# A change to a kernel

A Trainium2 kernel in raw Bass. Each change is traced through the code before it is run; then its result is given, and at the end why.

## The inputs

From the reference program:

~~~python
kernel_name = 'mk_xattn_ffn_d1_seqx_r8_81d914'
~~~

The reference program's inputs, by name, type and shape:

~~~text
x: float32 [8, 56, 128]
ctx_1024: float32 [8, 1500, 128]
mask_BxS_ik0: int32 [8, 56]
L0_xattn_Wq: float32 [128, 1024]
L0_xattn_Wkv: float32 [128, 2048]
L0_xattn_Wout: float32 [1024, 128]
L0_xattn_bout: float32 [128]
L0_ffn_w1: float32 [8, 128, 512]
L0_ffn_b1: float32 [8, 512]
L0_ffn_w2: float32 [8, 512, 128]
L0_ffn_b2: float32 [8, 128]
~~~

## The kernel

This version passes the check below. Parts that the changes do not touch are left out, as marked.

~~~python
from contextlib import ExitStack
import concourse.bass as bass
from concourse import mybir
F32 = mybir.dt.float32
F32R = mybir.dt.float32r
I32 = mybir.dt.int32
ALU = mybir.AluOpType
ACT = mybir.ActivationFunctionType
AX = mybir.AxisListType
HEADS = 16
DIM_HEAD = 64
SCALE = DIM_HEAD ** -0.5
MASK_NEG = 1000000.0
LN_EPS = 1e-5
GELU_CUBIC = 0.044715
GELU_SLOPE = 2.0 * (2.0 / 3.141592653589793) ** 0.5
P = 128
class Batch:
    def __init__(self, i, off):
        self.i, self.off, self.parity = i, off, off % 2
    def at(self, c, k):
        if self.i is None:
            return c * self.off + k
        return self.i * (2 * c) + (c * self.off + k)
    def later(self, n):
        return Batch(self.i, self.off + n)
    def pick(self, t):
        return t[:, self.off, :] if self.i is None else t[:, bass.ds(self.at(1, 0), 1), :].rearrange("p a q -> p (a q)")
class Tally:
    def __init__(self, per_round, rounds):
        self.per_round, self.rounds, self.n, self.i, self.start = per_round, rounds, 0, None, 0
    def enter(self, i):
        self.i, self.start = i, self.n
    def leave(self):
        assert self.n - self.start == self.per_round, (self.n - self.start, self.per_round)
        self.i, self.n = None, self.start + self.per_round * self.rounds
    def value(self, n=None):
        n = self.n if n is None else n
        return n if self.i is None else self.i * self.per_round + n
    def add(self):
        self.n += 1
        return self.value()
def wait(eng, sem, value):
    if not isinstance(value, int) or value > 0:
        eng.wait_ge(sem, value)
def xattn_ffn(nc, x_pairs, ctx, ctx_t, mask_q, wq_t, wk_t, wv_t, w_out, b_out, w1, b1_t, w2, b2, out):
    B, N, D = out.shape
    M = ctx.shape[1]
    E, _, FF = w1.shape
    TM = 12
    MT = M // TM
    Q = HEADS * N
    QT = Q // P
    CH = Q // 2
    KM = 3
    MC = M // KM
    PAIRS = B // 2
    ROUNDS = PAIRS - 1
    FT = FF // P
    HP = HEADS // 2
    TOK = 64
    RING = 3
    assert D == P and MT * TM == M and QT * P == Q and MC * KM == M and E == B and TM % RING == 0
    CTXT_LO_AT, QK_LO_AT, CTX_LO_AT = [2, 6, 7], [2, 3], [7, 8, 9]
    REFINE_AT, ATT_N_AT, CTX_HI_AT, Z_AT = (3, 3), (4, 3), (3, 2), (6, 2)
    QK_HI_AT = (0, 0)
    CTXT_HI_AT = [(0, 1), (0, 2), (1, 0)]
    MAX_AT = [
# ... lines 69 to 73 left out
    SUM_AT, Y_AT, ZT_AT, HID_AT, OUT_AT = (3, 0), (5, 2), (7, 2), (8, 1), (11, 2)
    SUM_DRAINED = (3, 2)
    FOLD_AT = [(3, 0), (3, 1), (3, 2), (4, 0)]
    SHIFT_AT = (0, 1)
    SEEDED = TM - 2
    assert all(len(m) == QT * KM and SHIFT_AT < m[0] for m in MAX_AT)
    FIRST_JOBS = 2 + 2 * QT * KM + 2 + 4
    ROUND_JOBS = 2 * (QT * KM + 2 + 2) + 4
    with ExitStack() as stack:
        def sb(name, shape, dt=F32):
            return stack.enter_context(nc.sbuf_tensor(name, shape, dt))
        def sem(name):
            return stack.enter_context(nc.semaphore(name))
        ctx_raw = sb("ctx_raw", [P, TM, D])
        ctxt_raw = sb("ctxt_raw", [P, M])
        ctx_hi = sb("ctx_hi", [P, 2, TM, D], F32R)
        ctx_lo = sb("ctx_lo", [P, 2, TM, D], F32R)
        ctxt_hi = sb("ctxt_hi", [P, 2, M], F32R)
        ctxt_lo = sb("ctxt_lo", [P, 2, M], F32R)
        qk = sb("qk", [P, B, Q])
        qk_hi = sb("qk_hi", [P, 2, Q], F32R)
        qk_lo = sb("qk_lo", [P, 2, Q], F32R)
        ex = sb("ex", [P, RING, Q])
        ex_hi = sb("ex_hi", [P, RING, Q], F32R)
        ex_lo = sb("ex_lo", [P, RING, Q], F32R)
        ex_sum = sb("ex_sum", [P, 2, Q])
        shift_diag = sb("shift_diag", [P, QT, P], F32R)
        shift_row = sb("shift_row", [P, Q])
# ... lines 102 to 140 left out
        ps_s = stack.enter_context(nc.psum_tensor("ps_s", [P, 2, 2, 512], F32))
        ps_a = stack.enter_context(nc.psum_tensor("ps_a", [P, 2, 512], F32))
        ps_x = stack.enter_context(nc.psum_tensor("ps_x", [P, 2, 512], F32))
        x_in, wvo_in, small_in = sem("x_in"), sem("wvo_in"), sem("small_in")
        wqk_in = [sem("wqk_in_first_half"), sem("wqk_in_second_half")]
        ctxt_in, ctx_in, ffn_in, out_stored = sem("ctxt_in"), sem("ctx_in"), sem("ffn_in"), sem("out_stored")
        const_step, ident_ready = sem("const_step"), sem("ident_ready")
        fold_filled, fold_drained = sem("fold_filled"), sem("fold_drained")
        later_filled, later_drained = sem("later_filled"), sem("later_drained")
        xn_ready, qk_filled, qk_drained = sem("xn_ready"), sem("qk_filled"), sem("qk_drained")
        ctxt_hi_ready, ctxt_lo_ready = sem("ctxt_hi_ready"), sem("ctxt_lo_ready")
        ctx_hi_ready, ctx_lo_ready = sem("ctx_hi_ready"), sem("ctx_lo_ready")
        qk_hi_ready, qk_lo_ready = sem("qk_hi_ready"), sem("qk_lo_ready")
        shift_ready, seeded = sem("shift_ready"), sem("seeded")
        scores_ready, ex_ready, ex_hi_ready, ex_lo_ready = sem("scores_ready"), sem("ex_ready"), sem("ex_hi_ready"), sem("ex_lo_ready")
        ex_summed, pv_done, att_ready = sem("ex_summed"), sem("pv_done"), sem("att_ready")
        job_ready, job_free = sem("job_ready"), sem("job_free")
        inv_ready, att_n_ready = sem("inv_ready"), sem("att_n_ready")
# ... lines 159 to 162 left out
        block = stack.enter_context(nc.Block())
        def half(t):
            return t.rearrange("p (c q) -> p c q", c=2)
        def folded_heads(w, n):
            return w[:, :, :].rearrange("p (j r) d -> p r j d", r=2)[:, n % 2, 4 * (n // 2):4 * (n // 2) + 4, :]
        def tokens_of(first, end):
            return xn_t[:, first:end, :].rearrange("p i (e n) -> p (i e) n", e=2)[:, :, 0:N]
        def later_bank(h):
            return ps_a[:, h % 2, 0:(B - 2) * N].rearrange("p (b n) -> p b n", n=N)
        def new_jobs():
            return Tally(ROUND_JOBS, ROUNDS)
        @block.sync
        def _(sp):
            sp.dma_start(x_tok[:, :, :], x_pairs).then_inc(x_in, 16)
            for half_in, j in zip(wqk_in, (0, HP // 2)):
                for w, w_t in enumerate((wq_t, wk_t)):
                    sp.dma_start(wqk_raw[:, w, j:j + HP // 2], w_t[:, j:j + HP // 2]).then_inc(half_in, 16)
            def load_batch(b):
                n = b.at(1, 0)
                wait(sp, ctxt_lo_ready, b.at(KM, 0))
                sp.dma_start(ctxt_raw[:, :], ctx_t[bass.ds(n, 1), :, :].rearrange("a d m -> d (a m)")).then_inc(ctxt_in, 16)
                wait(sp, ctx_lo_ready, b.at(KM, 0))
                sp.dma_start(ctx_raw[0:MT, :, :], ctx[bass.ds(n, 1), :, :].rearrange("a (t p) d -> p (a t) d", t=TM)).then_inc(ctx_in, 16)
            def load_experts(i):
                sp.dma_start(w1_sb[:, :, :], w1[bass.ds(i * 2, 2), :, :].rearrange("e d f -> d e f")).then_inc(ffn_in, 16)
                for e in range(2):
                    sp.dma_start(w2_sb[:, e, :, :], w2[bass.ds(i * 2 + e, 1), :, :].rearrange("a (t p) d -> p (a t) d", p=P)).then_inc(ffn_in, 16)
            def store_batch(i, e):
                sp.dma_start(out[bass.ds(i * 2 + e, 1), :, :].rearrange("a n d -> (a n) d"),
                             out_sb[TOK * e:TOK * e + N, :]).then_inc(out_stored, 16)
            def store_pair(i, drained):
                sp.wait_ge(job_free, drained)
                for e in range(2):
                    store_batch(i, e)
                sp.wait_ge(out_stored, i * 32 + 32)
            load_batch(Batch(None, 0))
            sp.dma_start(mask_sb[:, :], mask_q).then_inc(small_in, 16)
            sp.dma_start(b1_sb[:, :], b1_t).then_inc(small_in, 16)
            sp.dma_start(b2_sb[:, :, :], b2).then_inc(small_in, 16)
            sp.dma_start(bout_sb[:, :], b_out).then_inc(small_in, 16)
            sp.dma_start(wvo_raw[:, 0], wv_t).then_inc(wvo_in, 16)
            sp.dma_start(wvo_raw[:, 1], w_out).then_inc(wvo_in, 16)
            load_experts(0)
            load_batch(Batch(None, 1))
# ... lines 207 to 220 left out
        def _(pe):
            jobs = new_jobs()
            def job():
                wait(pe, job_free, jobs.value(jobs.n - 1))
                bank = jobs.n % 2
                jobs.add()
                return ps_x[:, bank, :]
            def fold(bank, raw, n):
                j0, r = 4 * (n // 2), n % 2
                for j in range(j0, j0 + 4):
                    mm = nc.tensor.matmul(bank[:, (j - j0) * P:(j - j0 + 1) * P],
                                          raw[64 * r:64 * r + 64, 0, j, :], raw[64 * r:64 * r + 64, 1, j, :],
                                          start=True, stop=True)
                return mm
            def fold_qk(n):
                wait(pe, fold_drained, n - 1)
                pe.wait_ge(wqk_in[n // 2], 32)
                fold(ps_a[:, n % 2, :], wqk_raw, n).then_inc(fold_filled, 1)
            def fold_vo_job(n):
                bank = job()
                if n == 0:
                    pe.wait_ge(wvo_in, 32)
                fold(bank, wvo_raw, n).then_inc(job_ready, 1)
            def queries(bank, j):
                for k in range(4):
                    mm = nc.tensor.matmul(bank[:, k * 2 * N:(k + 1) * 2 * N].rearrange("p (b n) -> p b n", n=N),
                                          w_qk[:, 4 * j + k, :], tokens_of(0, 1), start=True, stop=True)
                mm.then_inc(qk_filled, 1)
            def later_queries(h):
                wait(pe, later_drained, h - 1)
                nc.tensor.matmul(later_bank(h), w_qk[:, h, :], tokens_of(1, PAIRS), start=True, stop=True).then_inc(later_filled, 1)
            def scores(b, t, between):
                u = b.parity
                seed = t >= 2
                if seed:
                    pe.wait_ge(seeded, b.at(SEEDED, t - 1))
                else:
                    wait(pe, ex_hi_ready, b.at(TM, t - 1))
                if t == 0:
                    if b.i is None and b.off == 0:
                        pe.wait_ge(qk_drained, HEADS // 4)
                    pe.wait_ge(ctxt_lo_ready, b.at(KM, KM))
                    pe.wait_ge(qk_lo_ready, b.at(2, 2))
                rows = slice(t * MT, (t + 1) * MT)
# ... lines 265 to 272 left out
                if not seed:
                    pe.wait_ge(shift_ready, b.at(1, 1))
                    for c in range(2):
                        mm = shift_rows(dst[c], MT, c, start=False)
                mm.then_inc(scores_ready, 1)
            def shift_rows(dst, rows, c, start):
                diag = shift_diag[:, :, :].rearrange("p t q -> p (t q)")
                return nc.tensor.matmul(dst, ones_r[:, 0:rows], diag[:, c * CH:(c + 1) * CH], start=start, stop=True)
            def probs_ctx(b, t, between=None):
                u = b.parity
                pe.wait_ge(ex_lo_ready, b.at(TM, t + 1))
                if t == 0:
                    pe.wait_ge(ctx_lo_ready, b.at(KM, KM))
                    wait(pe, att_ready, b.at(1, 0))
                    if b.i is None and b.off == 0:
                        pe.wait_ge(later_drained, HEADS)
                terms = [(ctx_hi, ex_hi), (ctx_hi, ex_lo), (ctx_lo, ex_hi)]
                for n, (a, e) in enumerate(terms):
                    if n == 2 and between is not None:
                        between()
                    for c in range(2):
                        mm = nc.tensor.matmul(ps_a[:, c, 0:CH], a[0:MT, u, t, :], e[0:MT, t % RING, c * CH:(c + 1) * CH],
                                              start=(t == 0 and n == 0), stop=(t == TM - 1 and n == 2))
                mm.then_inc(pv_done, 1)
            def max_job(b, k, t):
                bank = job()
                u = b.parity
                nc.tensor.matmul(bank[:, 0:MC], qk_hi[:, u, t * P:(t + 1) * P], ctxt_hi[:, u, k * MC:(k + 1) * MC],
                                 start=True, stop=True).then_inc(job_ready, 1)
            def sum_jobs(b):
                pe.wait_ge(ex_summed, b.at(TM - 1, TM - 1))
                for c in range(2):
                    nc.tensor.matmul(job()[:, 0:CH], ones[0:MT, :], ex_sum[0:MT, b.parity, c * CH:(c + 1) * CH],
                                     start=True, stop=True).then_inc(job_ready, 1)
            def y_job(pair):
                bank = job()
                for h in range(HEADS):
                    if h == 0:
                        pe.wait_ge(att_n_ready, 1 + (pair.at_pair(1, 2) if pair.half is None else B - 1 + pair.half))
                    if h == HP and pair.half == 1:
                        pe.wait_ge(att_n_ready, 1 + B + 1)
                    mm = nc.tensor.matmul(bank[pair.tokens(), 0:D], att_n[:, h, pair.tokens()], w_vo[:, h, :],
                                          start=(h == 0), stop=(h == HEADS - 1))
                mm.then_inc(job_ready, 1)
            zt_drained = [None]
            def zt_job(pair):
                bank = job()
                pe.wait_ge(z_ready, pair.at_pair(1))
                tokens = pair.tokens()
                nc.tensor.transpose(bank[:, tokens], z[tokens, :], ident[tokens, tokens]).then_inc(job_ready, 1)
                zt_drained[0] = jobs.value()
            def hidden_job(pair):
                bank = job()
                pe.wait_ge(job_free, zt_drained[0])
                pe.wait_ge(ffn_in, pair.at_pair(1, 48))
                for e in pair.experts():
                    for f in range(FT):
                        g = e * FT + f
                        mm = nc.tensor.matmul(bank[:, g * TOK:(g + 1) * TOK], w1_sb[:, e, f * P:(f + 1) * P],
                                              z_t[:, e * TOK:(e + 1) * TOK], start=True, stop=True)
                mm.then_inc(job_ready, 1)
            def out_job(pair):
                bank = job()
                pe.wait_ge(gelu_ready, pair.at_pair(1))
                for e in pair.experts():
                    for f in range(FT):
                        mm = nc.tensor.matmul(bank[e * TOK:(e + 1) * TOK, 0:D], hid[:, e * FT + f, :], w2_sb[:, e, f, :],
                                              start=(f == 0), stop=(f == FT - 1))
                mm.then_inc(job_ready, 1)
            def iteration(b, prepare=True, pair=None):
                def jobs_at(at):
                    if at == SHIFT_AT:
                        for c in range(2):
                            shift_rows(job()[:, 0:CH], P, c, start=True).then_inc(job_ready, 1)
                    if b.off == 0 and at in FOLD_AT:
                        fold_vo_job(FOLD_AT.index(at))
                    if b.off > 0 and at == SUM_AT:
                        sum_jobs(b.later(-1))
                    if prepare and at in MAX_AT[b.parity]:
                        k, t = divmod(MAX_AT[b.parity].index(at), QT)
                        if t == 0:
                            pe.wait_ge(ctxt_hi_ready, b.later(1).at(KM, k + 1))
                        if (k, t) == (0, 0):
                            pe.wait_ge(qk_hi_ready, b.later(1).at(1, 0))
                        max_job(b.later(1), k, t)
                    if pair is not None:
                        for place, do in ((Y_AT, y_job), (ZT_AT, zt_job), (HID_AT, hidden_job), (OUT_AT, out_job)):
                            if at == place:
                                do(pair)
                for t in range(TM):
                    scores(b, t, lambda: jobs_at((t, 0)))
                    jobs_at((t, 1))
                    if t >= 2:
                        probs_ctx(b, t - 2, lambda: jobs_at((t, 2)))
                    elif b.off > 0:
                        probs_ctx(b.later(-1), TM - 2 + t, lambda: jobs_at((t, 2)))
                    else:
                        jobs_at((t, 2))
            def xnt_job(first, end, step):
                bank = job()
                pe.wait_ge(xn_ready, step)
                for i in range(first, end):
                    mm = nc.tensor.transpose(bank[:, (i - first) * P:(i - first + 1) * P], xn_tok[:, i, :], ident[:, :])
                mm.then_inc(job_ready, 1)
            def keep_clock(n):
                for _ in range(n):
                    nc.tensor.matmul(ps_s[:, 1, 1, 0:P], ones[:, :], ones[:, :], start=True, stop=True)
# ... lines 380 to 388 left out
            def next_max():
                nonlocal maxima
                t, k = divmod(maxima, KM)
                pe.wait_ge(qk_drained, -(-(t + 1) * P // (4 * N)))
                pe.wait_ge(ctxt_hi_ready, k + 1)
                max_job(first, k, t)
                maxima += 1
            def first_queries(j):
                if j % 2 == 0:
                    pe.wait_ge(fold_drained, j + 2)
                queries(ps_s[:, j // 2, j % 2, :], j)
# ... lines 400 to 435 left out
        def _(act):
            jobs = new_jobs()
            steps = Tally(2 * 2 + 1 + 1, ROUNDS)
            def exponentials(b, t):
                slot = t % RING
                src = ps_s[0:MT, t % 2, :, 0:CH]
                act.wait_ge(scores_ready, b.at(TM, t + 1))
                wait(act, ex_lo_ready, b.at(TM, t - RING + 1))
                wait(act, ex_summed, b.at(TM - 1, max(t - RING, 1)) if t >= RING else b.at(TM - 1, t - RING + 1))
                nc.scalar.activation(half(ex[0:MT, slot, :]), src, ACT.Exp, scale=SCALE).then_inc(ex_ready, 1)
                wait(act, pv_done, b.at(TM, t - RING + 1))
                nc.scalar.activation(half(ex_hi[0:MT, slot, :]), src, ACT.Exp, scale=SCALE).then_inc(ex_hi_ready, 1)
            def seed(b, t):
                act.wait_ge(ex_hi_ready, b.at(TM, t - 1))
                if t == 2:
                    act.wait_ge(job_free, jobs.value())
                nc.scalar.copy(ps_s[0:MT, t % 2, :, 0:CH], half(shift_row[0:MT, :])).then_inc(seeded, 1)
            def ctx_hi_chunk(b, k):
                act.wait_ge(ctx_in, b.at(16, 16))
                tiles = slice(k * TM // KM, (k + 1) * TM // KM)
                nc.scalar.copy(ctx_hi[0:MT, b.parity, tiles, :], ctx_raw[0:MT, tiles, :]).then_inc(ctx_hi_ready, 1)
            def att_out(b):
                act.wait_ge(pv_done, b.at(TM, TM))
                act.wait_ge(att_n_ready, b.at(1, 1))
                nc.scalar.copy(half(att[:, :]), ps_a[:, :, 0:CH]).then_inc(att_ready, 1)
            def inverse_sums(b):
                act.wait_ge(att_n_ready, b.at(1, 1))
                logs = []
                def logarithm(c):
                    n = jobs.n
                    jobs.add()
                    act.wait_ge(job_ready, jobs.value(n + 1))
                    nc.scalar.activation(log_sum[:, c * CH:(c + 1) * CH], ps_x[:, n % 2, 0:CH], ACT.Ln).then_inc(act_step, 1)
                    logs.append(steps.add())
                def inverse(c):
                    cols = slice(c * CH, (c + 1) * CH)
                    act.wait_ge(act_step, logs[c])
                    nc.scalar.activation(inv_sum[:, cols], log_sum[:, cols], ACT.Exp, scale=-1.0).then_inc(inv_ready, 1)
                logarithm(0)
                if b.off == B - 1:
# ... lines 476 to 481 left out
            def inverse_std(rows, first, end, value):
                act.wait_ge(var_ready, value)
                nc.scalar.activation(logv[rows, first:end], veps[rows, first:end], ACT.Ln).then_inc(act_step, 1)
                act.wait_ge(act_step, steps.add())
                nc.scalar.activation(rstd0[rows, first:end], logv[rows, first:end], ACT.Exp, scale=-0.5).then_inc(rstd_ready, 1)
            def gelu_exp(pair):
                act.wait_ge(gelu_in_ready, pair.at_pair(1))
                g = pair.tokens(2 * FT)
                nc.scalar.activation(hid_e[:, g, :], hid_u[:, g, :], ACT.Exp, scale=-GELU_SLOPE).then_inc(gelu_exp_ready, 1)
            def gelu_sigmoid(pair):
                act.wait_ge(gelu_capped, pair.at_pair(1))
                g = pair.tokens(2 * FT)
                nc.scalar.activation(hid_e[:, g, :], hid_u[:, g, :], ACT.Ln, bias=1.0).then_inc(act_step, 1)
                act.wait_ge(act_step, steps.add())
                nc.scalar.activation(hid_u[:, g, :], hid_e[:, g, :], ACT.Exp, scale=-1.0).then_inc(sigmoid_ready, 1)
            def iteration(b, prepare=True, pair=None):
                for t in range(TM):
                    if t == 0:
                        jobs.n += 2
                    if t == SUM_AT[0] and b.off > 0:
                        jobs.n += sum(at < SUM_AT for at in MAX_AT[b.parity]) if prepare else 0
                        inverse_sums(b.later(-1))
                        jobs.n += sum(at > SUM_AT for at in MAX_AT[b.parity]) if prepare else 0
                        jobs.n += 4 if pair is not None else 0
                    if pair is not None:
                        if t == Y_AT[0] + 1:
                            inverse_std(pair.tokens(), 0, 1, pair.at_pair(3))
                        if t == HID_AT[0] + 2:
                            gelu_exp(pair)
                        if t == HID_AT[0] + 3:
                            gelu_sigmoid(pair)
                    exponentials(b, t)
                    if t == 1 and b.off > 0:
                        att_out(b.later(-1))
                    if t + 2 < TM:
                        seed(b, t + 2)
            def drain_fold(n):
                act.wait_ge(fold_filled, n + 1)
                nc.scalar.copy(folded_heads(w_qk, n), ps_a[:, n % 2, :].rearrange("p (j d) -> p j d", d=P)).then_inc(fold_drained, 1)
            def drain_queries(j):
                act.wait_ge(qk_filled, j + 1)
                src = ps_s[:, j // 2, j % 2, 0:8 * N].rearrange("p (k e n) -> p k e n", k=4, e=2)
                cols = slice(j * 4 * N, (j + 1) * 4 * N)
                nc.scalar.copy(qk_hi[:, 0, cols].rearrange("p (k n) -> p k n", n=N), src[:, :, 0, :])
                nc.scalar.copy(qk[:, 0:2, cols].rearrange("p e (k n) -> p k e n", n=N), src).then_inc(qk_drained, 1)
            def drain_later_queries(h):
                act.wait_ge(later_filled, h + 1)
                nc.scalar.copy(qk[:, 2:B, h * N:(h + 1) * N], later_bank(h)).then_inc(later_drained, 1)
            nc.scalar.preload_act_table_set("natural_log_exp_and_others")
            inverse_std(slice(0, P), 0, 1, 1)
# ... lines 532 to 539 left out
            drain_queries(3)
            for h in range(HEADS):
                drain_later_queries(h)
                if h % 3 == 2 and h // 3 < KM:
                    ctx_hi_chunk(Batch(None, 0), h // 3)
            jobs.n = 2 + QT * KM
            iteration(Batch(None, 0))
            jobs.n = FIRST_JOBS
# ... lines 548 to 563 left out
        def _(dve):
# ... lines 565 to 567 left out
            def step(ins):
                ins.then_inc(vec_step, 1)
                dve.wait_ge(vec_step, steps.add())
            def filled():
                n = jobs.n
                dve.wait_ge(job_ready, jobs.value(n + 1))
                jobs.add()
                return ps_x[:, n % 2, :]
            def lo_part(b, t):
                slot = t % RING
                dve.wait_ge(ex_hi_ready, b.at(TM, t + 1))
                wait(dve, pv_done, b.at(TM, t - RING + 1))
                nc.vector.tensor_tensor(ex_lo[0:MT, slot, :], ex[0:MT, slot, :], ex_hi[0:MT, slot, :].bitcast(F32),
                                        ALU.subtract).then_inc(ex_lo_ready, 1)
            def max_part(k, t):
                nc.vector.tensor_reduce(chunk_max[:, k, t:t + 1], filled()[:, 0:MC], AX.X, ALU.max).then_inc(job_free, 1)
            def shifts(b):
                dve.wait_ge(job_free, jobs.value())
                step(nc.vector.tensor_reduce(row_max[:, 0, :], chunk_max[:, :, :].rearrange("p k t -> p t k"), AX.X, ALU.max))
                pen = negpen[:, b.off * QT:(b.off + 1) * QT] if b.i is None else negpen[:, bass.ds(b.at(QT, 0), QT)]
                step(nc.vector.scalar_tensor_tensor(out=row_max[:, 1, :], in0=row_max[:, 0, :], scalar=SCALE, in1=pen,
                                                    op0=ALU.mult, op1=ALU.add))
                step(nc.vector.scalar_tensor_tensor(out=row_max[:, 2, :], in0=row_max[:, 1, :], scalar=-1.0, in1=pen,
                                                    op0=ALU.mult, op1=ALU.add))
                nc.vector.tensor_tensor(shift_diag[:, :, :],
                                        ident8[:, :].unsqueeze(1).to_broadcast([P, QT, P]),
                                        row_max[:, 2, :].unsqueeze(2).to_broadcast([P, QT, P]), ALU.mult).then_inc(shift_ready, 1)
            def ctxt_hi_chunk(b, k):
                dve.wait_ge(ctxt_in, b.at(16, 16))
                nc.vector.tensor_copy(ctxt_hi[:, b.parity, k * MC:(k + 1) * MC], ctxt_raw[:, k * MC:(k + 1) * MC]).then_inc(ctxt_hi_ready, 1)
            def ctx_hi_chunk(b, k):
                dve.wait_ge(ctx_in, b.at(16, 16))
                tiles = slice(k * TM // KM, (k + 1) * TM // KM)
                nc.vector.tensor_copy(ctx_hi[0:MT, b.parity, tiles, :], ctx_raw[0:MT, tiles, :]).then_inc(ctx_hi_ready, 1)
            def qk_hi_part(b):
                wait(dve, scores_ready, b.at(TM, -TM))
                nc.vector.tensor_copy(qk_hi[:, b.parity, :], b.pick(qk)).then_inc(qk_hi_ready, 1)
            def drain_sum(b, c):
                bank = filled()
                cols = slice(c * CH, (c + 1) * CH)
                dve.wait_ge(inv_ready, b.at(2, c + 1))
                nc.vector.tensor_tensor(log_sum[:, cols], bank[:, 0:CH], inv_sum[:, cols], ALU.mult).then_inc(job_free, 1)
                drained[0] = jobs.value()
            def refine_inverse(first=0, end=HEADS):
                cols = slice(first * N, end * N)
                dve.wait_ge(job_free, drained[0])
                step(nc.vector.scalar_tensor_tensor(out=inv_sum[:, cols], in0=log_sum[:, cols], scalar=2.0, in1=inv_sum[:, cols],
                                                    op0=ALU.subtract, op1=ALU.mult, reverse0=True))
            def normalise_att(b, first=0, end=HEADS):
                cols = slice(first * N, end * N)
                dve.wait_ge(att_ready, b.at(1, 1))
                nc.vector.tensor_tensor(att_n[:, first:end, TOK * b.parity:TOK * b.parity + N],
                                        att[:, cols].rearrange("p (h n) -> p h n", n=N),
                                        inv_sum[:, cols].rearrange("p (h n) -> p h n", n=N), ALU.mult).then_inc(att_n_ready, 1)
            def refine_rstd(rows, first, end, value):
                c = slice(first, end)
                dve.wait_ge(rstd_ready, value)
                step(nc.vector.tensor_tensor(corr[rows, c], veps[rows, c], rstd0[rows, c], ALU.mult))
                step(nc.vector.tensor_tensor(rstd[rows, c], corr[rows, c], rstd0[rows, c], ALU.mult))
                step(nc.vector.tensor_scalar(corr[rows, c], rstd[rows, c], -0.5, 1.5, ALU.mult, ALU.add))
                step(nc.vector.tensor_tensor(rstd[rows, c], corr[rows, c], rstd0[rows, c], ALU.mult))
            def residual(pair):
                r = pair.tokens()
                bank = filled()
                nc.vector.tensor_tensor(x1[r, :], bank[r, 0:D], pair.pick(x_tok)[r], ALU.add).then_inc(job_free, 1)
                dve.wait_ge(job_free, jobs.value())
                step(nc.vector.bn_stats(stats[r, 0, :], x1[r, :]))
                nc.vector.tensor_tensor(x2[r, :], x1[r, :], pair.pick(b2_sb)[r], ALU.add)
                step(nc.vector.bn_aggr(meanvar[r, 0, :], stats[r, 0, :]))
                nc.vector.tensor_scalar(veps[r, 0:1], meanvar[r, 0, 1:2], LN_EPS, None, ALU.add).then_inc(var_ready, 1)
            def normalise(pair):
                r = pair.tokens()
                refine_rstd(r, 0, 1, pair.at_pair(3))
                nc.vector.tensor_scalar(z[r, :], x1[r, :], meanvar[r, 0, 0:1], rstd[r, 0:1], ALU.subtract, ALU.mult).then_inc(z_ready, 1)
            def z_transposed(pair):
                r = pair.tokens()
                nc.vector.tensor_copy(z_t[:, r], filled()[:, r]).then_inc(job_free, 1)
            def hidden(pair):
                bank = filled().rearrange("p (g n) -> p g n", n=TOK)
                n = 2 * FT
                g = pair.tokens(n)
                b1 = b1_sb[:, pair.off * n:(pair.off + 1) * n] if pair.i is None else b1_sb[:, bass.ds(pair.i * n, n)]
                nc.vector.tensor_tensor(hid[:, g, :], bank[:, g, :], b1.unsqueeze(2).to_broadcast([P, n, TOK])[:, g, :],
                                        ALU.add).then_inc(job_free, 1)
                dve.wait_ge(job_free, jobs.value())
                step(nc.vector.scalar_tensor_tensor(out=hid_e[:, g, :], in0=hid[:, g, :], scalar=GELU_CUBIC, in1=hid[:, g, :],
                                                    op0=ALU.mult, op1=ALU.mult))
                nc.vector.scalar_tensor_tensor(out=hid_u[:, g, :], in0=hid_e[:, g, :], scalar=1.0, in1=hid[:, g, :],
                                               op0=ALU.add, op1=ALU.mult).then_inc(gelu_in_ready, 1)
            def gelu_cap(pair):
                dve.wait_ge(gelu_exp_ready, pair.at_pair(1))
                g = pair.tokens(2 * FT)
                nc.vector.tensor_scalar(hid_u[:, g, :], hid_e[:, g, :], 2.0 ** 63, None, ALU.min).then_inc(gelu_capped, 1)
            def gelu(pair):
                dve.wait_ge(sigmoid_ready, pair.at_pair(1))
                g = pair.tokens(2 * FT)
                nc.vector.tensor_tensor(hid[:, g, :], hid[:, g, :], hid_u[:, g, :], ALU.mult).then_inc(gelu_ready, 1)
            def output(pair):
                r = pair.tokens()
                nc.vector.tensor_tensor(out_sb[r, :], filled()[r, 0:D], x2[r, :], ALU.add).then_inc(job_free, 1)
            def folded(n):
                nc.vector.tensor_copy(folded_heads(w_vo, n), filled().rearrange("p (j d) -> p j d", d=P)).then_inc(job_free, 1)
            def xn_transposed(first, end):
                nc.vector.tensor_copy(xn_t[:, first:end, :].rearrange("p i n -> p (i n)"),
                                      filled()[:, 0:(end - first) * P]).then_inc(job_free, 1)
            def iteration(b, prepare=True, pair=None):
                def drain(at):
                    if at == SHIFT_AT:
                        wait(dve, seeded, b.at(SEEDED, 0))
                        for c in range(2):
                            nc.vector.tensor_copy(shift_row[:, c * CH:(c + 1) * CH], filled()[:, 0:CH]).then_inc(job_free, 1)
                    if b.off == 0 and at in FOLD_AT:
                        folded(FOLD_AT.index(at))
                    if b.off > 0 and at == SUM_DRAINED:
                        for c in range(2):
                            drain_sum(b.later(-1), c)
                    if prepare and at in MAX_AT[b.parity]:
                        max_part(*divmod(MAX_AT[b.parity].index(at), QT))
                    if pair is not None:
                        if at == Y_AT:
                            residual(pair)
                        if at == ZT_AT:
                            z_transposed(pair)
                        if at == HID_AT:
                            hidden(pair)
                        if at == OUT_AT:
                            output(pair)
                def between(at):
                    if prepare and at == QK_HI_AT:
                        qk_hi_part(b.later(1))
                    if prepare and at in CTXT_HI_AT:
                        ctxt_hi_chunk(b.later(1), CTXT_HI_AT.index(at))
                    if b.off > 0 and at == REFINE_AT:
                        refine_inverse()
                    if b.off > 0 and at == ATT_N_AT:
                        normalise_att(b.later(-1))
                    if prepare and at == CTX_HI_AT:
                        for k in range(KM):
                            ctx_hi_chunk(b.later(1), k)
                    if pair is not None and at == Z_AT:
                        normalise(pair)
                    if pair is not None and at == (HID_AT[0] + 2, 1):
                        gelu_cap(pair)
                    if pair is not None and at == (HID_AT[0] + 3, 1):
                        gelu(pair)
                    if prepare and at == (TM - 1, 1):
                        shifts(b.later(1))
                for t in range(TM):
                    drain((t, 0))
                    between((t, 0))
                    if t > 0:
                        lo_part(b, t - 1)
                    elif b.off > 0:
                        lo_part(b.later(-1), TM - 1)
                    between((t, 1))
                    drain((t, 1))
                    between((t, 2))
                    drain((t, 2))
                    between((t, 3))
            def statistics(first, end):
                for i in range(first, end):
                    nc.vector.bn_stats(stats[:, i, :], x_tok[:, i, :]).then_inc(vec_step, 1)
                    steps.add()
                dve.wait_ge(vec_step, steps.value())
                for i in range(first, end):
                    nc.vector.bn_aggr(meanvar[:, i, :], stats[:, i, :]).then_inc(vec_step, 1)
                    steps.add()
                dve.wait_ge(vec_step, steps.value())
                nc.vector.tensor_scalar(veps[:, first:end], meanvar[:, first:end, 1], LN_EPS, None, ALU.add).then_inc(var_ready, 1)
            def norm_x(first, end, value):
                refine_rstd(slice(0, P), first, end, value)
                for i in range(first, end):
                    ins = nc.vector.tensor_scalar(xn_tok[:, i, :], x_tok[:, i, :], meanvar[:, i, 0:1], rstd[:, i:i + 1],
                                                  ALU.subtract, ALU.mult)
                ins.then_inc(xn_ready, 1)
# ... lines 743 to 764 left out
            iteration(Batch(None, 0))
            dve.wait_ge(att_n_ready, 1)
            with dve.Fori(0, ROUNDS) as i:
                jobs.enter(i)
# ... lines 769 to 772 left out
            steps.leave()
            last = Batch(None, B - 1)
            iteration(last, prepare=False, pair=Pair(None, ROUNDS, half=0))
            lo_part(last, TM - 1)
            for c in range(2):
                drain_sum(last, c)
                refine_inverse(c * HP, (c + 1) * HP)
# ... lines 780 to 789 left out
        def _(pool):
            def add_tile(b, t):
                pool.wait_ge(ex_ready, b.at(TM, t + 1))
                dst = ex_sum[0:MT, b.parity, :]
                left = ex[0:MT, 0, :] if t == 1 else dst
                if t > 1:
                    pool.wait_ge(ex_summed, b.at(TM - 1, t - 1))
                nc.gpsimd.tensor_tensor(dst, left, ex[0:MT, t % RING, :], ALU.add).then_inc(ex_summed, 1)
            def qk_lo_chunk(b, c):
                if b.i is None and b.off == 0:
                    pool.wait_ge(qk_drained, 2 * (c + 1))
                else:
                    pool.wait_ge(qk_hi_ready, b.at(1, 0))
                cols = slice(c * CH, (c + 1) * CH)
                nc.gpsimd.tensor_tensor(qk_lo[:, b.parity, cols], b.pick(qk)[:, cols], qk_hi[:, b.parity, cols].bitcast(F32),
                                        ALU.subtract).then_inc(qk_lo_ready, 1)
            def ctxt_lo_chunk(b, k):
                pool.wait_ge(ctxt_hi_ready, b.at(KM, k + 1))
                cols = slice(k * MC, (k + 1) * MC)
                nc.gpsimd.tensor_tensor(ctxt_lo[:, b.parity, cols], ctxt_raw[:, cols], ctxt_hi[:, b.parity, cols].bitcast(F32),
                                        ALU.subtract).then_inc(ctxt_lo_ready, 1)
            def ctx_lo_chunk(b, k):
                pool.wait_ge(ctx_hi_ready, b.at(KM, k + 1))
                tiles = slice(k * TM // KM, (k + 1) * TM // KM)
                nc.gpsimd.tensor_tensor(ctx_lo[0:MT, b.parity, tiles, :], ctx_raw[0:MT, tiles, :],
                                        ctx_hi[0:MT, b.parity, tiles, :].bitcast(F32), ALU.subtract).then_inc(ctx_lo_ready, 1)
            def iteration(b, prepare=True):
                for t in range(TM):
                    if t > 0:
                        add_tile(b, t)
                    if b.off == 0 and t == FOLD_AT[-1][0] + 2:
                        pool.wait_ge(job_free, FIRST_JOBS - sum(at > FOLD_AT[-1] for at in MAX_AT[0]))
                        nc.gpsimd.memset(att_n[:, :, :], 0.0).then_inc(att_n_ready, 1)
                    if prepare and t in QK_LO_AT:
                        qk_lo_chunk(b.later(1), QK_LO_AT.index(t))
                    if prepare and t in CTXT_LO_AT:
                        ctxt_lo_chunk(b.later(1), CTXT_LO_AT.index(t))
                    if prepare and t in CTX_LO_AT:
                        ctx_lo_chunk(b.later(1), CTX_LO_AT.index(t))
            nc.gpsimd.memset(ident[:, :], 0.0).then_inc(const_step, 1)
            pool.wait_ge(const_step, 1)
            nc.gpsimd.affine_select(out=ident[:, :], in_=ident[:, :], compare_op=ALU.not_equal, fill=1.0, base=0,
                                    pattern=[[-1, P]], channel_multiplier=1).then_inc(ident_ready, 1)
            for k in range(KM):
                ctxt_lo_chunk(Batch(None, 0), k)
            for c in range(2):
                qk_lo_chunk(Batch(None, 0), c)
            for k in range(KM):
                ctx_lo_chunk(Batch(None, 0), k)
            iteration(Batch(None, 0))
            with pool.Fori(0, ROUNDS) as i:
                iteration(Batch(i, 1))
                iteration(Batch(i, 2))
            iteration(Batch(None, B - 1), prepare=False)
class Pair:
    def __init__(self, i, off=0, half=None):
        self.i, self.off, self.half = i, off, half
    def at_pair(self, k, c=1):
        later = 1 if self.half == 1 and c == 1 else 0
        return c * (self.off + k) + later if self.i is None else self.i * c + c * (self.off + k)
    def pick(self, t):
        return t[:, self.off, :] if self.i is None else t[:, bass.ds(self.i + self.off, 1), :].rearrange("p a d -> p (a d)")
    def tokens(self, width=P):
        return slice(0, width) if self.half is None else slice(self.half * width // 2, (self.half + 1) * width // 2)
    def experts(self):
        return (0, 1) if self.half is None else (self.half,)
def kernel(x, ctx_1024, mask_BxS_ik0, L0_xattn_Wq, L0_xattn_Wkv, L0_xattn_Wout, L0_xattn_bout,
# ... lines 857 to 860 left out
    x, ctx, mask, wq, wkv, wout, bout, w1, b1, w2, b2 = (
        np.asarray(a) for a in (x, ctx_1024, mask_BxS_ik0, L0_xattn_Wq, L0_xattn_Wkv, L0_xattn_Wout, L0_xattn_bout,
                                L0_ffn_w1, L0_ffn_b1, L0_ffn_w2, L0_ffn_b2))
    B, N, D = x.shape
# ... lines 865 to 867 left out
    mask_q = np.tile(mask, (1, HEADS)).reshape(B, -1, P).transpose(2, 0, 1).reshape(P, -1)
# ... lines 869 to 882 left out
    args = [nc.dram_tensor(k, a.shape, mybir.dt.from_np(a.dtype), kind="ExternalInput").ap() for k, a in arrays.items()]
    out = nc.dram_tensor("out_y", (B, N, D), F32, kind="ExternalOutput").ap()
# ... lines 885 to 888 left out
~~~

## The check

Each version is built for the chip and then run in the instruction-level simulator with its race detector on. The run must end, and the outputs must be finite and agree with the reference within bounds. A version can fail by a data race, a semaphore race, a deadlock, NaN or inf, wrong values, a read of memory that it has not written, or a refusal by the build. The simulator fills memory that was never written with NaN and refuses most reads of bytes that still belong to an earlier tile.

## Change 1, to the kernel above

~~~diff
--- before.py
+++ after.py
@@ -22,6 +22,10 @@
         if self.i is None:
             return c * self.off + k
         return self.i * (2 * c) + (c * self.off + k)
+    def at_every_other(self, c, k):
+        if self.i is None:
+            return c * (self.off // 2) + k
+        return self.i * c + (c * (self.off // 2) + k)
     def later(self, n):
         return Batch(self.i, self.off + n)
     def pick(self, t):
@@ -59,10 +63,10 @@
     FT = FF // P
     HP = HEADS // 2
     TOK = 64
-    RING = 3
+    RING = 6
     assert D == P and MT * TM == M and QT * P == Q and MC * KM == M and E == B and TM % RING == 0
-    CTXT_LO_AT, QK_LO_AT, CTX_LO_AT = [2, 6, 7], [2, 3], [7, 8, 9]
-    REFINE_AT, ATT_N_AT, CTX_HI_AT, Z_AT = (3, 3), (4, 3), (3, 2), (6, 2)
+    CTXT_LO_AT, QK_LO_AT = [2, 6, 7], [2, 3]
+    REFINE_AT, ATT_N_AT, Z_AT = (3, 3), (4, 3), (6, 2)
     QK_HI_AT = (0, 0)
     CTXT_HI_AT = [(0, 1), (0, 2), (1, 0)]
     MAX_AT = [
@@ -84,18 +88,14 @@
             return stack.enter_context(nc.sbuf_tensor(name, shape, dt))
         def sem(name):
             return stack.enter_context(nc.semaphore(name))
-        ctx_raw = sb("ctx_raw", [P, TM, D])
+        ctx_sb = sb("ctx_sb", [P, 2, TM, D])
         ctxt_raw = sb("ctxt_raw", [P, M])
-        ctx_hi = sb("ctx_hi", [P, 2, TM, D], F32R)
-        ctx_lo = sb("ctx_lo", [P, 2, TM, D], F32R)
         ctxt_hi = sb("ctxt_hi", [P, 2, M], F32R)
         ctxt_lo = sb("ctxt_lo", [P, 2, M], F32R)
         qk = sb("qk", [P, B, Q])
         qk_hi = sb("qk_hi", [P, 2, Q], F32R)
         qk_lo = sb("qk_lo", [P, 2, Q], F32R)
         ex = sb("ex", [P, RING, Q])
-        ex_hi = sb("ex_hi", [P, RING, Q], F32R)
-        ex_lo = sb("ex_lo", [P, RING, Q], F32R)
         ex_sum = sb("ex_sum", [P, 2, Q])
         shift_diag = sb("shift_diag", [P, QT, P], F32R)
         shift_row = sb("shift_row", [P, Q])
@@ -143,16 +143,16 @@
         ps_x = stack.enter_context(nc.psum_tensor("ps_x", [P, 2, 512], F32))
         x_in, wvo_in, small_in = sem("x_in"), sem("wvo_in"), sem("small_in")
         wqk_in = [sem("wqk_in_first_half"), sem("wqk_in_second_half")]
-        ctxt_in, ctx_in, ffn_in, out_stored = sem("ctxt_in"), sem("ctx_in"), sem("ffn_in"), sem("out_stored")
+        ctxt_in, ffn_in, out_stored = sem("ctxt_in"), sem("ffn_in"), sem("out_stored")
+        ctx_in = [sem("ctx_in_even"), sem("ctx_in_odd")]
         const_step, ident_ready = sem("const_step"), sem("ident_ready")
         fold_filled, fold_drained = sem("fold_filled"), sem("fold_drained")
         later_filled, later_drained = sem("later_filled"), sem("later_drained")
         xn_ready, qk_filled, qk_drained = sem("xn_ready"), sem("qk_filled"), sem("qk_drained")
         ctxt_hi_ready, ctxt_lo_ready = sem("ctxt_hi_ready"), sem("ctxt_lo_ready")
-        ctx_hi_ready, ctx_lo_ready = sem("ctx_hi_ready"), sem("ctx_lo_ready")
         qk_hi_ready, qk_lo_ready = sem("qk_hi_ready"), sem("qk_lo_ready")
         shift_ready, seeded = sem("shift_ready"), sem("seeded")
-        scores_ready, ex_ready, ex_hi_ready, ex_lo_ready = sem("scores_ready"), sem("ex_ready"), sem("ex_hi_ready"), sem("ex_lo_ready")
+        scores_ready, ex_ready = sem("scores_ready"), sem("ex_ready")
         ex_summed, pv_done, att_ready = sem("ex_summed"), sem("pv_done"), sem("att_ready")
         job_ready, job_free = sem("job_ready"), sem("job_free")
         inv_ready, att_n_ready = sem("inv_ready"), sem("att_n_ready")
@@ -181,8 +181,8 @@
                 n = b.at(1, 0)
                 wait(sp, ctxt_lo_ready, b.at(KM, 0))
                 sp.dma_start(ctxt_raw[:, :], ctx_t[bass.ds(n, 1), :, :].rearrange("a d m -> d (a m)")).then_inc(ctxt_in, 16)
-                wait(sp, ctx_lo_ready, b.at(KM, 0))
-                sp.dma_start(ctx_raw[0:MT, :, :], ctx[bass.ds(n, 1), :, :].rearrange("a (t p) d -> p (a t) d", t=TM)).then_inc(ctx_in, 16)
+                wait(sp, pv_done, b.at(TM, -TM))
+                sp.dma_start(ctx_sb[0:MT, b.parity, :, :], ctx[bass.ds(n, 1), :, :].rearrange("a (t p) d -> p (a t) d", t=TM)).then_inc(ctx_in[b.parity], 16)
             def load_experts(i):
                 sp.dma_start(w1_sb[:, :, :], w1[bass.ds(i * 2, 2), :, :].rearrange("e d f -> d e f")).then_inc(ffn_in, 16)
                 for e in range(2):
@@ -255,7 +255,7 @@
                 if seed:
                     pe.wait_ge(seeded, b.at(SEEDED, t - 1))
                 else:
-                    wait(pe, ex_hi_ready, b.at(TM, t - 1))
+                    wait(pe, ex_ready, b.at(TM, t - 1))
                 if t == 0:
                     if b.i is None and b.off == 0:
                         pe.wait_ge(qk_drained, HEADS // 4)
@@ -280,19 +280,17 @@
                 return nc.tensor.matmul(dst, ones_r[:, 0:rows], diag[:, c * CH:(c + 1) * CH], start=start, stop=True)
             def probs_ctx(b, t, between=None):
                 u = b.parity
-                pe.wait_ge(ex_lo_ready, b.at(TM, t + 1))
+                pe.wait_ge(ex_ready, b.at(TM, t + 1))
                 if t == 0:
-                    pe.wait_ge(ctx_lo_ready, b.at(KM, KM))
+                    pe.wait_ge(ctx_in[b.parity], b.at_every_other(16, 16))
                     wait(pe, att_ready, b.at(1, 0))
                     if b.i is None and b.off == 0:
                         pe.wait_ge(later_drained, HEADS)
-                terms = [(ctx_hi, ex_hi), (ctx_hi, ex_lo), (ctx_lo, ex_hi)]
-                for n, (a, e) in enumerate(terms):
-                    if n == 2 and between is not None:
+                for c in range(2):
+                    if c == 1 and between is not None:
                         between()
-                    for c in range(2):
-                        mm = nc.tensor.matmul(ps_a[:, c, 0:CH], a[0:MT, u, t, :], e[0:MT, t % RING, c * CH:(c + 1) * CH],
-                                              start=(t == 0 and n == 0), stop=(t == TM - 1 and n == 2))
+                    mm = nc.tensor.matmul(ps_a[:, c, 0:CH], ctx_sb[0:MT, u, t, :], ex[0:MT, t % RING, c * CH:(c + 1) * CH],
+                                          start=(t == 0), stop=(t == TM - 1))
                 mm.then_inc(pv_done, 1)
             def max_job(b, k, t):
                 bank = job()
@@ -440,20 +438,14 @@
                 slot = t % RING
                 src = ps_s[0:MT, t % 2, :, 0:CH]
                 act.wait_ge(scores_ready, b.at(TM, t + 1))
-                wait(act, ex_lo_ready, b.at(TM, t - RING + 1))
+                wait(act, pv_done, b.at(TM, t - RING + 1))
                 wait(act, ex_summed, b.at(TM - 1, max(t - RING, 1)) if t >= RING else b.at(TM - 1, t - RING + 1))
                 nc.scalar.activation(half(ex[0:MT, slot, :]), src, ACT.Exp, scale=SCALE).then_inc(ex_ready, 1)
-                wait(act, pv_done, b.at(TM, t - RING + 1))
-                nc.scalar.activation(half(ex_hi[0:MT, slot, :]), src, ACT.Exp, scale=SCALE).then_inc(ex_hi_ready, 1)
             def seed(b, t):
-                act.wait_ge(ex_hi_ready, b.at(TM, t - 1))
+                act.wait_ge(ex_ready, b.at(TM, t - 1))
                 if t == 2:
                     act.wait_ge(job_free, jobs.value())
                 nc.scalar.copy(ps_s[0:MT, t % 2, :, 0:CH], half(shift_row[0:MT, :])).then_inc(seeded, 1)
-            def ctx_hi_chunk(b, k):
-                act.wait_ge(ctx_in, b.at(16, 16))
-                tiles = slice(k * TM // KM, (k + 1) * TM // KM)
-                nc.scalar.copy(ctx_hi[0:MT, b.parity, tiles, :], ctx_raw[0:MT, tiles, :]).then_inc(ctx_hi_ready, 1)
             def att_out(b):
                 act.wait_ge(pv_done, b.at(TM, TM))
                 act.wait_ge(att_n_ready, b.at(1, 1))
@@ -540,8 +532,6 @@
             drain_queries(3)
             for h in range(HEADS):
                 drain_later_queries(h)
-                if h % 3 == 2 and h // 3 < KM:
-                    ctx_hi_chunk(Batch(None, 0), h // 3)
             jobs.n = 2 + QT * KM
             iteration(Batch(None, 0))
             jobs.n = FIRST_JOBS
@@ -573,12 +563,6 @@
                 dve.wait_ge(job_ready, jobs.value(n + 1))
                 jobs.add()
                 return ps_x[:, n % 2, :]
-            def lo_part(b, t):
-                slot = t % RING
-                dve.wait_ge(ex_hi_ready, b.at(TM, t + 1))
-                wait(dve, pv_done, b.at(TM, t - RING + 1))
-                nc.vector.tensor_tensor(ex_lo[0:MT, slot, :], ex[0:MT, slot, :], ex_hi[0:MT, slot, :].bitcast(F32),
-                                        ALU.subtract).then_inc(ex_lo_ready, 1)
             def max_part(k, t):
                 nc.vector.tensor_reduce(chunk_max[:, k, t:t + 1], filled()[:, 0:MC], AX.X, ALU.max).then_inc(job_free, 1)
             def shifts(b):
@@ -595,10 +579,6 @@
             def ctxt_hi_chunk(b, k):
                 dve.wait_ge(ctxt_in, b.at(16, 16))
                 nc.vector.tensor_copy(ctxt_hi[:, b.parity, k * MC:(k + 1) * MC], ctxt_raw[:, k * MC:(k + 1) * MC]).then_inc(ctxt_hi_ready, 1)
-            def ctx_hi_chunk(b, k):
-                dve.wait_ge(ctx_in, b.at(16, 16))
-                tiles = slice(k * TM // KM, (k + 1) * TM // KM)
-                nc.vector.tensor_copy(ctx_hi[0:MT, b.parity, tiles, :], ctx_raw[0:MT, tiles, :]).then_inc(ctx_hi_ready, 1)
             def qk_hi_part(b):
                 wait(dve, scores_ready, b.at(TM, -TM))
                 nc.vector.tensor_copy(qk_hi[:, b.parity, :], b.pick(qk)).then_inc(qk_hi_ready, 1)
@@ -701,9 +681,6 @@
                         refine_inverse()
                     if b.off > 0 and at == ATT_N_AT:
                         normalise_att(b.later(-1))
-                    if prepare and at == CTX_HI_AT:
-                        for k in range(KM):
-                            ctx_hi_chunk(b.later(1), k)
                     if pair is not None and at == Z_AT:
                         normalise(pair)
                     if pair is not None and at == (HID_AT[0] + 2, 1):
@@ -715,10 +692,6 @@
                 for t in range(TM):
                     drain((t, 0))
                     between((t, 0))
-                    if t > 0:
-                        lo_part(b, t - 1)
-                    elif b.off > 0:
-                        lo_part(b.later(-1), TM - 1)
                     between((t, 1))
                     drain((t, 1))
                     between((t, 2))
@@ -773,7 +746,6 @@
             steps.leave()
             last = Batch(None, B - 1)
             iteration(last, prepare=False, pair=Pair(None, ROUNDS, half=0))
-            lo_part(last, TM - 1)
             for c in range(2):
                 drain_sum(last, c)
                 refine_inverse(c * HP, (c + 1) * HP)
@@ -808,11 +780,6 @@
                 cols = slice(k * MC, (k + 1) * MC)
                 nc.gpsimd.tensor_tensor(ctxt_lo[:, b.parity, cols], ctxt_raw[:, cols], ctxt_hi[:, b.parity, cols].bitcast(F32),
                                         ALU.subtract).then_inc(ctxt_lo_ready, 1)
-            def ctx_lo_chunk(b, k):
-                pool.wait_ge(ctx_hi_ready, b.at(KM, k + 1))
-                tiles = slice(k * TM // KM, (k + 1) * TM // KM)
-                nc.gpsimd.tensor_tensor(ctx_lo[0:MT, b.parity, tiles, :], ctx_raw[0:MT, tiles, :],
-                                        ctx_hi[0:MT, b.parity, tiles, :].bitcast(F32), ALU.subtract).then_inc(ctx_lo_ready, 1)
             def iteration(b, prepare=True):
                 for t in range(TM):
                     if t > 0:
@@ -824,8 +791,6 @@
                         qk_lo_chunk(b.later(1), QK_LO_AT.index(t))
                     if prepare and t in CTXT_LO_AT:
                         ctxt_lo_chunk(b.later(1), CTXT_LO_AT.index(t))
-                    if prepare and t in CTX_LO_AT:
-                        ctx_lo_chunk(b.later(1), CTX_LO_AT.index(t))
             nc.gpsimd.memset(ident[:, :], 0.0).then_inc(const_step, 1)
             pool.wait_ge(const_step, 1)
             nc.gpsimd.affine_select(out=ident[:, :], in_=ident[:, :], compare_op=ALU.not_equal, fill=1.0, base=0,
@@ -834,8 +799,6 @@
                 ctxt_lo_chunk(Batch(None, 0), k)
             for c in range(2):
                 qk_lo_chunk(Batch(None, 0), c)
-            for k in range(KM):
-                ctx_lo_chunk(Batch(None, 0), k)
             iteration(Batch(None, 0))
             with pool.Fori(0, ROUNDS) as i:
                 iteration(Batch(i, 1))
~~~

### Trace

1. Hunks in order.
 - `at_every_other` is a new index helper.
 - `RING` goes from 3 to 6; `CTX_LO_AT` and `CTX_HI_AT` go.
 - `ctx_raw`, `ctx_hi`, `ctx_lo`, `ex_hi`, `ex_lo` go; `ctx_sb` [P, 2, TM, D] in F32 arrives.
 - `ctx_in` becomes an even/odd pair; `ctx_hi_ready`, `ctx_lo_ready`, `ex_hi_ready`, `ex_lo_ready` go.
 - `load_batch` fills `ctx_sb` by parity after a `pv_done` wait.
 - `scores` and `seed` wait on `ex_ready`.
 - `probs_ctx` does two F32 matmuls per tile instead of six F32R ones.
 - `exponentials` writes only `ex`.
 - Vector loses `lo_part` and `ctx_hi_chunk`, Scalar `ctx_hi_chunk`, GpSimd `ctx_lo_chunk`.

2. Space: `ex` goes from three buffers of 3Q to one of 6Q, and ctx from 5·TM·D to 2·TM·D. This shrinks, so there is no sum to form.

3. Does `ctx_in[b.parity]` with `at_every_other(16, 16)` name the right load? Batch 0 waits even ≥ 16. Batch(i,1) is batch 2i+1, the (i+1)th odd load, and gives 16i+16. Batch(i,2) is batch 2i+2, the (i+2)th even load, and gives 16i+16+16. Batch(None, B-1) gives 16·(B/2−1)+16, the last odd load. Batch(i,0), made by `later(-1)`, only runs tiles 10 and 11, with no t == 0 wait. All values match.

4. Can two loads share one count in flight? The DMA page of the Trainium skill warns that a later DMA's engine increments can satisfy an earlier wait. Load b waits `pv_done` ≥ `b.at(TM, -TM)` = 12(b−1). Batch b−2, the previous on that semaphore, was waited for by PE before its first product, so its 16 had arrived. The next load on the same parity cannot start earlier. Even and odd loads may overlap, but they use different semaphores. This is closed.

5. Is `ctx_sb` overwritten too early? Batch 2 goes to plane 0 after `pv_done` ≥ 12, meaning tiles 0 to 11 of batch 0. Batch 3 waits 24. For batches 0 and 1 the values are −12 and 0, so `wait` skips, and the planes are fresh. The increment sits on the c = 1 matmul; c = 0 precedes it, and PE matmuls complete in program order. Only rows 0:MT are written and only those are read.

6. Can the later SP wait deadlock? `load_batch(2)` sends ctxt first, after `ctxt_lo_ready` ≥ 6 in iteration 0 at t = 7, then blocks until `pv_done` is 12. That comes from iteration 1 at t = 1, which needs batch 2's ctxt at most, already sent. Ctx of 2 is first read in iteration 2 at t = 2. Then `load_batch(3)` sends ctxt for iteration 2 and blocks until 24, reached in iteration 2 at t = 1. The SP loop itself is left out. Since iteration 2 prepares batch 3, its ctxt load must already come ahead of `store_pair` of the pair finished in that iteration, so the ctx wait ends before the store is needed. No cycle shows.

7. The ring of `ex`. Tile 6 takes slot 0: `pv_done` ≥ 12b+1 (tile 0 consumed) and `ex_summed` ≥ 11b+max(0,1), the add that reads tiles 0 and 1. Tile 7: 12b+2 and 11b+1, again the add of tile 1. Tile 11: 12b+6 and 11b+5, tile 5. Next batch t = 0: 12b−5 = 12(b−1)+7, tile 6 consumed; 11b−5 = 11(b−1)+6, tile 6 added. At t = 5: 12b and 11b, tile 11. Slots are correct since 12 is divisible by 6. PE only runs two tiles behind and the ring holds six, so no wait points forward.

8. Score banks. `seed(b, t)` waits `ex_ready` ≥ 12b+t−1, meaning tile t−2, the only reader of that bank now, has finished. PE then waits `seeded`. Unseeded t = 0 waits 12b−1, tile 10 of the previous batch (bank 0); t = 1 waits 12b, tile 11 (bank 1). The ScalarE read is therefore over before the PE write, and no bank collision follows. The lines inside `scores` that issue the products are partly left out.

9. The new matmul: `ctx_sb[0:MT, u, t, :]` by `ex[0:MT, t % RING, ...]`, F32 with F32, output in one bank of CH columns. The kernel's `sum_jobs` has the same dtype and width. `start=(t == 0)` comes once per bank, and c = 0 and c = 1 use separate banks of `ps_a`. `between()` writes only `ps_x` between them. `att_ready` and `later_drained` still guard the first write. Scalar's `att_out` waits 12 products. Precision rises rather than falls.

10. Did removing `lo_part` take away pacing that Vector relied on? `qk_hi_part(b+1)` has its own `scores_ready` wait for 12b, so all scores of b−1 are done before `qk_hi` and, later on the same queue, `ctxt_hi` of that parity are overwritten. Reading `qk[:, 2]` needs Scalar's later drains: `scores_ready` ≥ 12 comes after PE's `later_drained` wait at tile 0 of probs. Iteration 0 reads `qk[:, 1]` after the first maximum jobs, which PE issued after `qk_drained`.

11. `shifts(b+1)` overwrites `shift_diag`, read by scores t = 0 and 1. Was `lo_part` the only order? Vector first consumes QT·KM maximum jobs, all later than (0, 1). MAX_AT is partly left out, but a maximum at t ≥ 2 is issued after scores(1), and in-order PE completion then orders it. Its `job_free` wait covers `chunk_max`. `shift_row` has its `seeded` wait.

12. The rest of Vector. `att_n`, `hid`, `z_t` are paced by `filled()`. `out_sb` rewriting is ordered through store, `out_stored`, `ffn_in`, `hidden_job`. `inv_sum` and `log_sum` are kept by `att_n_ready` and `inv_ready`.

13. GpSimd: `ex_sum` plane reuse in batch b at t = 1 waits `ex_ready` for tile 1, which follows `scores(b, 1)`, itself after `sum_jobs(b-2)` on PE. Removing `ctx_lo_chunk` leaves this chain intact. The memset of `att_n` keeps its `job_free` wait.

14. Weighing: no fault found. The riskiest new access is the DMA into `ctx_sb`, closed by `wait(sp, pv_done, b.at(TM, -TM))` with the split `ctx_in`. Residual risk lies in the left-out SP loop and in the pacing by MAX_AT. The forecast is a pass.

Verdict before the run: it passes the check (chance of passing: 84 in 100).

### Result

The version passed the check. It also gave the right result on a Trainium2 chip.

## Why change 1 passed

A near version failed with a semaphore race:

~~~text
SemaphoreRace: PE (I-391) waits for semaphore $106 ctx_in >= 16, which can be met by SP (I-58) (incremented it to 16) and also by SP (I-70) (incremented it to 32): on hardware the wait may pass after either.
~~~

From that version to this one:

~~~diff
--- before.py
+++ after.py
@@ -23,4 +23,8 @@
             return c * self.off + k
         return self.i * (2 * c) + (c * self.off + k)
+    def at_every_other(self, c, k):
+        if self.i is None:
+            return c * (self.off // 2) + k
+        return self.i * c + (c * (self.off // 2) + k)
     def later(self, n):
         return Batch(self.i, self.off + n)
@@ -140,5 +144,6 @@
         x_in, wvo_in, small_in = sem("x_in"), sem("wvo_in"), sem("small_in")
         wqk_in = [sem("wqk_in_first_half"), sem("wqk_in_second_half")]
-        ctxt_in, ctx_in, ffn_in, out_stored = sem("ctxt_in"), sem("ctx_in"), sem("ffn_in"), sem("out_stored")
+        ctxt_in, ffn_in, out_stored = sem("ctxt_in"), sem("ffn_in"), sem("out_stored")
+        ctx_in = [sem("ctx_in_even"), sem("ctx_in_odd")]
         const_step, ident_ready = sem("const_step"), sem("ident_ready")
         fold_filled, fold_drained = sem("fold_filled"), sem("fold_drained")
@@ -178,5 +183,5 @@
                 sp.dma_start(ctxt_raw[:, :], ctx_t[bass.ds(n, 1), :, :].rearrange("a d m -> d (a m)")).then_inc(ctxt_in, 16)
                 wait(sp, pv_done, b.at(TM, -TM))
-                sp.dma_start(ctx_sb[0:MT, b.parity, :, :], ctx[bass.ds(n, 1), :, :].rearrange("a (t p) d -> p (a t) d", t=TM)).then_inc(ctx_in, 16)
+                sp.dma_start(ctx_sb[0:MT, b.parity, :, :], ctx[bass.ds(n, 1), :, :].rearrange("a (t p) d -> p (a t) d", t=TM)).then_inc(ctx_in[b.parity], 16)
             def load_experts(i):
                 sp.dma_start(w1_sb[:, :, :], w1[bass.ds(i * 2, 2), :, :].rearrange("e d f -> d e f")).then_inc(ffn_in, 16)
@@ -278,5 +283,5 @@
                 pe.wait_ge(ex_ready, b.at(TM, t + 1))
                 if t == 0:
-                    pe.wait_ge(ctx_in, b.at(16, 16))
+                    pe.wait_ge(ctx_in[b.parity], b.at_every_other(16, 16))
                     wait(pe, att_ready, b.at(1, 0))
                     if b.i is None and b.off == 0:
~~~

The riskiest place is the load of `ctx_sb`. The old load waited `wait(sp, ctx_lo_ready, b.at(KM, 0))`, so batch 1's load could start only after batch 0's had landed and been split. The new guard, `wait(sp, pv_done, b.at(TM, -TM))`, gives -12 for batch 0 and 0 for batch 1, and `wait` skips both. The first two context loads can therefore be in flight together.

The near version counted both on one `ctx_in`. Its message says PE's wait for `ctx_in >= 16` can be met by SP (I-58), which took it to 16, and also by SP (I-70), which took it to 32. These are likely the loads of batches 0 and 1. The rule is in the message and in the Trainium skill's DMA page: two DMAs in flight sharing a semaphore can fill each other's count, so each in-flight slot that is waited for alone needs its own.

The passing version increments `ctx_in[b.parity]` and waits `b.at_every_other(16, 16)`: 16 for batches 0 and 1, 32 for batches 2 and 3. On one parity, the load of b waits for `pv_done` of 12(b-1), the end of batch b-2. PE's products of b-2 came after its own `ctx_in` wait, so that load had landed.

The trace in hindsight. The forecast was right, with step 4 deciding: it cites the shared-count warning and shows that loads on one parity cannot overlap; step 3 has the counts right.

Step 6's "`ctxt_lo_ready` ≥ 6 in iteration 0 at t = 7" can be recounted: `load_batch(2)` waits `b.at(KM, 0)` = 6, and GpSimd splits batch 0's three chunks in the prologue and batch 1's three at `CTXT_LO_AT` 2, 6, 7 of iteration 0.

Step 6 rested on the left-out SP loop, step 11 on the partly left-out `MAX_AT`, and step 8 on the partly left-out `scores`. The passing run settles the first for deadlock and the other two for the simulated schedule, and the chip result was also right.

To carry over. When a buffer becomes double-buffered and its load guard is relaxed, check whether two loads can now be in flight on one semaphore while a wait counts only one of them; if so, count each slot separately and recompute the wait values per slot.
